# A change to a kernel

A Trainium2 kernel in raw Bass. Each change is traced through the code before it is run; then its result is given, and at the end why.

## The kernel

This version passes the check below.

~~~python
import concourse.bass as bass
from concourse import mybir
from contextlib import ExitStack
SELECTED = [5, 6, 8, 10, 14, 16, 18, 19, 20]
ROWS_SELECTED = 1000
TABLES = 26
GATHERED = [f for f in range(TABLES) if f not in SELECTED]
FEATURES = TABLES + 1
SLOT_FEATURES = [0] + [1 + f for f in GATHERED + SELECTED]
SHIFTS = (FEATURES + 1) // 2
P = 128
STRIPS = 4
def pair_places():
    seen, places = set(), []
    for slot in range(FEATURES):
        for shift in range(1, SHIFTS + 1):
            a, b = divmod(slot * FEATURES + slot + shift, FEATURES)
            if a >= FEATURES or (min(a, b), max(a, b)) in seen:
                places.append(None)
                continue
            seen.add((min(a, b), max(a, b)))
            low, high = sorted((SLOT_FEATURES[a], SLOT_FEATURES[b]))
            places.append(low * FEATURES - low * (low + 1) // 2 + high - low - 1)
    assert len(seen) == FEATURES * (FEATURES - 1) // 2
    return places
def build_tower(nc, dense_t, ids_gather, ids_select, tables, table_rows, w1_dense, w1_pairs, b1_cols,
                w2_rows, b2_cols, w3_cols, out):
    fp32 = mybir.dt.float32
    fp32r = mybir.dt.float32r
    int32 = mybir.dt.int32
    ALU = mybir.AluOpType
    ACT = mybir.ActivationFunctionType
    D, B = dense_t.shape
    H1 = w1_dense.shape[2]
    H2 = w2_rows.shape[2]
    M1, M2 = H1 // P, H2 // P
    CHUNKS = B // P
    COLS = P // STRIPS
    FOUR = STRIPS * FEATURES
    BLOCKS = 3
    PER_BLOCK = FEATURES // BLOCKS
    PAIR_P = PER_BLOCK * SHIFTS
    SQUARE = FEATURES + 1
    NG, NS = len(GATHERED), len(SELECTED)
    KS = table_rows.shape[2]
    GROUPS = -(-NG // 4)
    SIZES = [4] * (GROUPS - 3) + [NG - 4 * (GROUPS - 2) - 2, 4, 2]
    STARTS = [sum(SIZES[:g]) for g in range(GROUPS)]
    FILLS, FILL_COLS = 4, 8
    HALF_COLS = FILL_COLS // 2
    turns = [(c, g) for c in range(CHUNKS) for g in range(GROUPS)]
    index_of = {cg: n for n, cg in enumerate(turns)}
    FIRST_GRAM = 2 * GROUPS
    BEFORE_LAYER1 = 3
    assert GROUPS == BEFORE_LAYER1 + 2
    turned_by = [i if i < NS - 2 else FIRST_GRAM - 2 * (NS - 1 - i) for i in range(NS)]
    assert turned_by == sorted(turned_by)
    WARM_UP = 12
    RAW = 3
    ctx = ExitStack()
    with ctx:
        def sb(name, shape, dt=fp32):
            return ctx.enter_context(nc.sbuf_tensor(name, shape, dt))
        def pb(name, shape):
            return ctx.enter_context(nc.psum_tensor(name, shape, fp32))
        def sem(name):
            return ctx.enter_context(nc.semaphore(name))
        ids = sb("ids", [P, CHUNKS * NG], int32)
        ids_rep = sb("ids_rep", [P, RAW, B], int32)
        row_int = sb("row_int", [P, KS], int32)
        row_id = sb("row_id", [P, KS])
        minus_row_id = sb("minus_row_id", [P, KS])
        select = [sb(f"select{i}", [P, KS, B], fp32r) for i in range(2)]
        table = sb("table", [P, RAW, KS, D])
        table_hi = [sb(f"table_hi{i}", [P, KS, D], fp32r) for i in range(2)]
        table_lo = [sb(f"table_lo{i}", [P, KS, D], fp32r) for i in range(2)]
        rows = sb("rows", [P, 2, NG, D])
        feats = sb("feats", [D, B, FEATURES])
        dense = sb("dense", [D, B])
        products = sb("products", [FOUR, 2, FOUR, COLS])
        zeros = sb("zeros", [P, B], mybir.dt.bfloat16)
        distance = sb("distance", [P, B])
        pair_rows = sb("pair_rows", [PAIR_P, BLOCKS, P])
        ident = sb("ident", [P, P])
        w1d = sb("w1d", [D, 2, H1])
        w1d_sum = sb("w1d_sum", [D, H1])
        w1p = sb("w1p", [PAIR_P, BLOCKS, H1])
        w2 = sb("w2", [P, M1, H2])
        w3 = sb("w3", [P, M2])
        b1 = sb("b1", [P, M1])
        b2 = sb("b2", [P, M2])
        h1 = sb("h1", [P, M1, P])
        h2 = sb("h2", [P, M2, P])
        y = sb("y", [1, B])
        scratch = nc.dram_tensor("pairs_scratch", (SQUARE, FEATURES, P), fp32, kind="Internal").ap()
        turned = [pb(f"turned{i}", [D, 4, P]) for i in range(2)]
        gram = [pb(f"gram{i}", [P, FILL_COLS, P]) for i in range(2)]
        mlp = [pb(f"mlp{i}", [P, 4, P]) for i in range(2)]
        mlp_of = [mlp if c < CHUNKS - 1 else turned for c in range(CHUNKS)]
        looked_up = [gram[i // 2][:, 4 * (i % 2):4 * (i % 2) + 4, :].rearrange("p k n -> p (k n)")
                     for i in range(4)]
        ids_in = sem("ids_in")
        dense_in = sem("dense_in")
        ids_rep_in = [sem(f"ids_rep_in{i}") for i in range(RAW)]
        table_in = [sem(f"table_in{i}") for i in range(RAW)]
        w1d_in = sem("w1d_in")
        w1p_in = sem("w1p_in")
        w2_in = sem("w2_in")
        small_in = sem("small_in")
        ident_done = sem("ident_done")
        row_int_done = sem("row_int_done")
        row_id_done = sem("row_id_done")
        zeros_done = sem("zeros_done")
        zeros_out = sem("zeros_out")
        w1_summed = sem("w1_summed")
        gathered = [[sem(f"gathered{half}_{n}") for n in range(NG)] for half in range(2)]
        hi_done = sem("hi_done")
        lo_done = sem("lo_done")
        select_done = sem("select_done")
        distance_done = sem("distance_done")
        select_act = sem("select_act")
        table_used = sem("table_used")
        table_placed = sem("table_placed")
        group_turned = sem("group_turned")
        placed_act = sem("placed_act")
        placed_dve = sem("placed_dve")
        dense_placed = sem("dense_placed")
        fill_done = sem("fill_done")
        kept_act = sem("kept_act")
        kept_dve = sem("kept_dve")
        pairs_out = sem("pairs_out")
        pairs_in = [sem(f"pairs_in{j}") for j in range(BLOCKS)]
        last_strip_out = sem("last_strip_out")
        last_block_in = sem("last_block_in")
        layer1_done = sem("layer1_done")
        h1_act = sem("h1_act")
        h1_dve = sem("h1_dve")
        layer2_done = sem("layer2_done")
        h2_act = sem("h2_act")
        h2_dve = sem("h2_dve")
        layer3_done = sem("layer3_done")
        y_done = sem("y_done")
        out_stored = sem("out_stored")
        block = ctx.enter_context(nc.Block())
        def store_strip(engine, c, strip):
            own = slice(FEATURES * strip, FEATURES * (strip + 1))
            return engine.dma_start(scratch[0:FEATURES, :, strip * COLS:(strip + 1) * COLS],
                                    products[own, c % 2, own, :])
        def load_block(engine, j):
            source = bass.AP(scratch.tensor, (PER_BLOCK * j * (FEATURES + 1) + 1) * P,
                             [[(FEATURES + 1) * P, PER_BLOCK], [P, SHIFTS], [1, P]])
            return engine.dma_start(pair_rows[:, j, :], source)
        def keep_half(engine_copy, c, n, half):
            at = n * FILL_COLS + half * HALF_COLS
            return engine_copy(products[:, c % 2, :, at:at + HALF_COLS].rearrange("p q t -> p t q"),
                               gram[n % 2][0:FOUR, half * HALF_COLS:(half + 1) * HALF_COLS, 0:FOUR])
        def group_to_feats(engine_copy, n):
            c, g = turns[n]
            lo, size = STARTS[g] + 1, SIZES[g]
            return engine_copy(feats[:, c * P:(c + 1) * P, lo:lo + size].rearrange("d b f -> d f b"),
                               turned[n % 2][:, 0:size, :])
        def on_vector(n):
            return n >= FIRST_GRAM and n % 2 == 1
        def wait_placed(engine, n):
            engine.wait_ge(placed_act, sum(not on_vector(i) for i in range(n + 1)))
            if any(on_vector(i) for i in range(n + 1)):
                engine.wait_ge(placed_dve, sum(on_vector(i) for i in range(n + 1)))
        @block.sync
        def _(sp):
            sp.dma_start(ids[:, :], ids_gather).then_inc(ids_in, 16)
            for i in range(NS):
                everywhere = ids_select[i:i + 1, :].broadcast_to([P, B])
                if i >= RAW:
                    sp.wait_ge(lo_done, i - RAW + 1)
                    sp.wait_ge(select_done, (KS - 1) * (i - RAW + 1))
                    sp.wait_ge(select_act, i - RAW + 1)
                sp.dma_start(ids_rep[:, i % RAW, :], everywhere).then_inc(ids_rep_in[i % RAW], 16)
                sp.dma_start(table[:, i % RAW, :, :], table_rows[i]).then_inc(table_in[i % RAW], 16)
                if i == RAW:
                    sp.dma_start(dense[:, :], dense_t).then_inc(dense_in, 16)
            sp.dma_start(w1p[:, :, :], w1_pairs).then_inc(w1p_in, 16)
            sp.dma_start(w1d[:, :, :], w1_dense).then_inc(w1d_in, 16)
            sp.dma_start(w2[:, :, :], w2_rows).then_inc(w2_in, 16)
            sp.dma_start(b1[:, :], b1_cols).then_inc(small_in, 16)
            sp.dma_start(b2[:, :], b2_cols).then_inc(small_in, 16)
            sp.dma_start(w3[:, :], w3_cols).then_inc(small_in, 16)
            sp.wait_ge(zeros_done, 1)
            sp.dma_start(scratch[FEATURES, 0:SHIFTS, :],
                         zeros[0:SHIFTS, 0:2 * P].bitcast(fp32)).then_inc(zeros_out, 16)
            sp.wait_ge(zeros_out, 16)
            for c in range(CHUNKS):
                last = c == CHUNKS - 1
                if c >= 1:
                    for j in range(BLOCKS):
                        sp.wait_ge(pairs_in[j], 16 * c)
                sp.wait_ge(kept_act, FILLS * (c + 1))
                sp.wait_ge(kept_dve, FILLS * (c + 1))
                for strip in range(STRIPS - last):
                    store_strip(sp, c, strip).then_inc(pairs_out, 16)
                if c >= 1:
                    sp.wait_ge(layer1_done, 2 * c)
                sp.wait_ge(pairs_out, 16 * (STRIPS * (c + 1) - last))
                if last:
                    sp.wait_ge(last_strip_out, 16)
                for j in range(BLOCKS - last):
                    load_block(sp, j).then_inc(pairs_in[j], 16)
            sp.wait_ge(y_done, CHUNKS)
            sp.dma_start(out, y[:, :]).then_inc(out_stored, 16)
            sp.wait_ge(out_stored, 16)
        @block.gpsimd
        def _(pool):
            pool.iota(row_int[:, :], [[1, KS]], base=0, channel_multiplier=KS).then_inc(row_int_done, 1)
            pool.memset(ident[:, :], 0.0).then_inc(ident_done, 1)
            pool.wait_ge(ident_done, 1)
            pool.affine_select(out=ident[:, :], in_=ident[:, :], compare_op=ALU.not_equal, fill=1.0,
                               base=0, pattern=[[-1, P]], channel_multiplier=1).then_inc(ident_done, 1)
            pool.wait_ge(ids_in, 16)
            for c in range(CHUNKS):
                for n in range(NG):
                    if c >= 2 and n in STARTS:
                        pool.wait_ge(group_turned, index_of[c - 2, STARTS.index(n)] + 1)
                    col = c * NG + n
                    pool.indirect_dma_start(
                        rows[:, c % 2, n, :], None, tables[GATHERED[n]],
                        bass.IndirectOffsetOnAxis(ids[:, col:col + 1], 0)).then_inc(gathered[c % 2][n], 16)
            for j in range(BLOCKS):
                pool.wait_ge(pairs_in[j], 16 * (CHUNKS - 1))
            pool.wait_ge(kept_act, FILLS * CHUNKS)
            pool.wait_ge(kept_dve, FILLS * CHUNKS)
            store_strip(pool, CHUNKS - 1, STRIPS - 1).then_inc(last_strip_out, 16)
            pool.wait_ge(layer1_done, 2 * (CHUNKS - 1))
            pool.wait_ge(pairs_out, 16 * (STRIPS * CHUNKS - 1))
            pool.wait_ge(last_strip_out, 16)
            load_block(pool, BLOCKS - 1).then_inc(last_block_in, 16)
        @block.scalar
        def _(act):
            def split(i):
                act.wait_ge(table_in[i % RAW], 16 * (i // RAW + 1))
                if i >= 2:
                    act.wait_ge(table_used, i - 1)
                nc.scalar.copy(table_hi[i % 2][:, :, :], table[:, i % RAW, :, :]).then_inc(hi_done, 1)
            def select_last(i):
                act.wait_ge(ids_rep_in[i % RAW], 16 * (i // RAW + 1))
                if i >= 1:
                    act.wait_ge(select_act, i)
                nc.scalar.activation(distance[:, :], ids_rep[:, i % RAW, :], ACT.Abs,
                                     bias=minus_row_id[:, KS - 1:KS]).then_inc(distance_done, 1)
                act.wait_ge(distance_done, i + 1)
                nc.scalar.activation(select[i % 2][:, KS - 1, :], distance[:, :], ACT.Relu, bias=1.0,
                                     scale=-1.0).then_inc(select_act, 1)
            def place_dense():
                act.wait_ge(dense_in, 16)
                for c in range(CHUNKS):
                    now = slice(c * P, (c + 1) * P)
                    op = nc.scalar.copy(feats[:, now, 0].rearrange("d (t s) -> d t s", s=STRIPS),
                                        dense[:, now].rearrange("d (s t) -> d t s", s=STRIPS))
                op.then_inc(dense_placed, 1)
            def place_table(i):
                act.wait_ge(table_used, i + 1)
                nc.scalar.copy(feats[:, :, 1 + NG + i], looked_up[i % 4]).then_inc(table_placed, 1)
            def place_group(n):
                act.wait_ge(group_turned, n + 1)
                group_to_feats(nc.scalar.copy, n).then_inc(placed_act, 1)
            def keep(c):
                for n in range(FILLS):
                    act.wait_ge(fill_done, FILLS * c + n + 1)
                    if n == 0 and c >= 2:
                        act.wait_ge(pairs_out, 16 * STRIPS * (c - 1))
                    keep_half(nc.scalar.copy, c, n, 0).then_inc(kept_act, 1)
            def activate1(c):
                act.wait_ge(layer1_done, 2 * c + 1)
                for m in range(M1 // 2):
                    nc.scalar.activation(h1[:, m, :], mlp_of[c][0][:, m, :], ACT.Relu,
                                         bias=b1[:, m:m + 1]).then_inc(h1_act, 1)
            def activate2(c):
                act.wait_ge(layer2_done, 2 * c + 1)
                nc.scalar.activation(h2[:, 0, :], mlp[0][:, 0, :], ACT.Relu, bias=b2[:, 0:1]).then_inc(h2_act, 1)
            def keep_y(c):
                act.wait_ge(layer3_done, c + 1)
                nc.scalar.copy(y[0:1, c * P:(c + 1) * P], mlp[0][0:1, 0, :]).then_inc(y_done, 1)
            split(0)
            act.wait_ge(row_id_done, 2)
            select_last(0)
            split(1)
            select_last(1)
            for i in range(NS):
                place_table(i)
                if i + 2 < NS:
                    split(i + 2)
                for n in range(turned_by[i - 1] if i else 0, turned_by[i]):
                    place_group(n)
                if i + 2 < NS:
                    select_last(i + 2)
                if i == 4:
                    place_dense()
            keep(0)
            keep(1)
            act.wait_ge(small_in, 48)
            for c in range(2, CHUNKS):
                for g in range(GROUPS):
                    if g == BEFORE_LAYER1:
                        activate1(c - 2)
                    if g == BEFORE_LAYER1 + 1:
                        activate2(c - 2)
                    if not on_vector(index_of[c, g]):
                        place_group(index_of[c, g])
                keep_y(c - 2)
                keep(c)
            for c in range(CHUNKS - 2, CHUNKS):
                activate1(c)
                activate2(c)
                keep_y(c)
        @block.vector
        def _(dve):
            def make_select(i):
                dve.wait_ge(ids_rep_in[i % RAW], 16 * (i // RAW + 1))
                if i >= 2:
                    dve.wait_ge(table_used, i - 1)
                for k in range(KS - 1):
                    nc.vector.tensor_scalar(select[i % 2][:, k, :], ids_rep[:, i % RAW, :], row_id[:, k:k + 1],
                                            None, ALU.is_equal).then_inc(select_done, 1)
            def split(i):
                dve.wait_ge(hi_done, i + 1)
                nc.vector.tensor_tensor(table_lo[i % 2][:, :, :], table[:, i % RAW, :, :],
                                        table_hi[i % 2][:, :, :].bitcast(fp32), ALU.subtract).then_inc(lo_done, 1)
            def keep(c):
                for n in range(FILLS):
                    dve.wait_ge(fill_done, FILLS * c + n + 1)
                    if n == 0 and c >= 2:
                        dve.wait_ge(pairs_out, 16 * STRIPS * (c - 1))
                    keep_half(nc.vector.tensor_copy, c, n, 1).then_inc(kept_dve, 1)
            def place_group(n):
                dve.wait_ge(group_turned, n + 1)
                group_to_feats(nc.vector.tensor_copy, n).then_inc(placed_dve, 1)
            def rectify1(c):
                dve.wait_ge(layer1_done, 2 * c + 2)
                for m in range(M1 // 2, M1):
                    nc.vector.tensor_scalar(h1[:, m, :], mlp_of[c][1][:, m - M1 // 2, :], b1[:, m:m + 1], 0.0,
                                            ALU.add, ALU.max).then_inc(h1_dve, 1)
            def rectify2(c):
                dve.wait_ge(layer2_done, 2 * c + 2)
                nc.vector.tensor_scalar(h2[:, 1, :], mlp[1][:, 0, :], b2[:, 1:2], 0.0,
                                        ALU.add, ALU.max).then_inc(h2_dve, 1)
            nc.vector.memset(zeros[:, :], 0.0).then_inc(zeros_done, 1)
            dve.wait_ge(row_int_done, 1)
            nc.vector.tensor_copy(row_id[:, :], row_int[:, :]).then_inc(row_id_done, 1)
            nc.vector.tensor_scalar(minus_row_id[:, :], row_int[:, :], -1.0, None, ALU.mult).then_inc(row_id_done, 1)
            dve.wait_ge(row_id_done, 1)
            for i in range(NS):
                make_select(i)
                split(i)
            dve.wait_ge(w1d_in, 16)
            nc.vector.tensor_tensor(w1d_sum[:, :], w1d[:, 0, :], w1d[:, 1, :], ALU.add).then_inc(w1_summed, 1)
            keep(0)
            keep(1)
            dve.wait_ge(small_in, 48)
            for c in range(2, CHUNKS):
                for g in range(GROUPS):
                    if g == BEFORE_LAYER1:
                        rectify1(c - 2)
                    if g == BEFORE_LAYER1 + 1:
                        rectify2(c - 2)
                    if on_vector(index_of[c, g]):
                        place_group(index_of[c, g])
                keep(c)
            for c in range(CHUNKS - 2, CHUNKS):
                rectify1(c)
                rectify2(c)
        @block.tensor
        def _(pe):
            def look_up(i):
                pe.wait_ge(hi_done, i + 1)
                if i >= 4:
                    pe.wait_ge(table_placed, i - 3)
                for k in range(KS):
                    if k < KS - 1:
                        pe.wait_ge(select_done, (KS - 1) * i + k + 1)
                    else:
                        pe.wait_ge(select_act, i + 1)
                    nc.tensor.matmul(looked_up[i % 4], table_hi[i % 2][:, k, :], select[i % 2][:, k, :],
                                     start=(k == 0), stop=False)
                pe.wait_ge(lo_done, i + 1)
                for k in range(KS):
                    op = nc.tensor.matmul(looked_up[i % 4], table_lo[i % 2][:, k, :], select[i % 2][:, k, :],
                                          start=False, stop=(k == KS - 1))
                op.then_inc(table_used, 1)
            def turn(n):
                c, g = turns[n]
                if n >= 2:
                    wait_placed(pe, n - 2)
                for i in range(SIZES[g]):
                    pe.wait_ge(gathered[c % 2][STARTS[g] + i], 16 * (c // 2 + 1))
                    op = nc.tensor.transpose(turned[n % 2][:, i, :], rows[:, c % 2, STARTS[g] + i, :], ident[:, :])
                op.then_inc(group_turned, 1)
            def grams(c):
                wait_placed(pe, GROUPS * (c + 1) - 1)
                if c == 0:
                    pe.wait_ge(table_placed, NS)
                    pe.wait_ge(dense_placed, 1)
                for n in range(FILLS):
                    if FILLS * c + n >= 2:
                        pe.wait_ge(kept_act, FILLS * c + n - 1)
                        pe.wait_ge(kept_dve, FILLS * c + n - 1)
                    for k in range(FILL_COLS):
                        at = c * P + (n * FILL_COLS + k) * STRIPS
                        four = feats[:, at:at + STRIPS, :].rearrange("d s f -> d (s f)")
                        op = nc.tensor.matmul(gram[n % 2][0:FOUR, k, 0:FOUR], four, four, start=True, stop=True)
                    op.then_inc(fill_done, 1)
            def layer1(c, blocks):
                for k in blocks:
                    if k == 0:
                        if c == 0:
                            pe.wait_ge(w1_summed, 1)
                            pe.wait_ge(w1p_in, 16)
                            pe.wait_ge(w2_in, 16)
                            pe.wait_ge(small_in, 48)
                        elif c < CHUNKS - 1:
                            pe.wait_ge(y_done, c)
                        weights, moving = w1d_sum[:, :], dense[:, c * P:(c + 1) * P]
                    else:
                        if k == BLOCKS and c == CHUNKS - 1:
                            pe.wait_ge(last_block_in, 16)
                        else:
                            pe.wait_ge(pairs_in[k - 1], 16 * (c + 1))
                        weights, moving = w1p[:, k - 1, :], pair_rows[:, k - 1, :]
                    for m in range(M1):
                        op = nc.tensor.matmul(mlp_of[c][m // 2][:, m % 2, :], weights[:, m * P:(m + 1) * P], moving,
                                              start=(k == 0 and m % 2 == 0), stop=(k == BLOCKS),
                                              skip_group_check=True)
                        if k == BLOCKS and m % 2:
                            op.then_inc(layer1_done, 1)
            def layer2(c):
                HALF = M1 // 2
                if c == CHUNKS - 1:
                    pe.wait_ge(y_done, c)
                else:
                    pe.wait_ge(h1_act, HALF * (c + 1))
                for m in range(M2):
                    for k in range(M1):
                        if m == 0:
                            pe.wait_ge(h1_act if k < HALF else h1_dve, HALF * c + k % HALF + 1)
                        op = nc.tensor.matmul(mlp[m][:, 0, :], w2[:, k, m * P:(m + 1) * P], h1[:, k, :],
                                              start=(k == 0), stop=(k == M1 - 1))
                    op.then_inc(layer2_done, 1)
            def layer3(c):
                for k in range(M2):
                    pe.wait_ge(h2_act if k == 0 else h2_dve, c + 1)
                    op = nc.tensor.matmul(mlp[0][0:1, 0, :], w3[:, k:k + 1], h2[:, k, :],
                                          start=(k == 0), stop=(k == M2 - 1))
                op.then_inc(layer3_done, 1)
            pe.wait_ge(zeros_done, 1)
            for _ in range(WARM_UP):
                nc.tensor.matmul(mlp[1][:, :, :].rearrange("p m n -> p (m n)"), zeros[:, 0:P], zeros[:, :],
                                 start=True, stop=True)
            pe.wait_ge(ident_done, 2)
            for i in range(NS):
                look_up(i)
                for n in range(turned_by[i - 1] if i else 0, turned_by[i]):
                    turn(n)
            grams(0)
            grams(1)
            for c in range(2, CHUNKS):
                groups = [index_of[c, g] for g in range(GROUPS)]
                for n in groups[:BEFORE_LAYER1 - 1]:
                    turn(n)
                layer1(c - 2, [0])
                turn(groups[BEFORE_LAYER1 - 1])
                layer1(c - 2, range(1, BLOCKS + 1))
                turn(groups[BEFORE_LAYER1])
                layer2(c - 2)
                turn(groups[BEFORE_LAYER1 + 1])
                layer3(c - 2)
                grams(c)
            layer1(CHUNKS - 2, range(BLOCKS + 1))
            layer1(CHUNKS - 1, [0])
            layer2(CHUNKS - 2)
            layer3(CHUNKS - 2)
            layer1(CHUNKS - 1, range(1, BLOCKS + 1))
            layer2(CHUNKS - 1)
            layer3(CHUNKS - 1)
def kernel(**inputs):
    import numpy as np
    import concourse.bacc as bacc
    from concourse import mybir
    from concourse.bass_utils import run_bass_kernel_spmd
    w1 = np.asarray(inputs["W_top1"])
    w2 = np.asarray(inputs["W_top2"])
    x = np.asarray(inputs["r_dense_features"])
    ids = np.asarray(inputs["ids"])
    batch, d = x.shape
    n_pairs = FEATURES * (FEATURES - 1) // 2
    h1, h2 = w2.shape
    w1_places = np.stack([np.zeros_like(w1[0]) if row is None else w1[d + row] for row in pair_places()])
    ids_cts = ids.reshape(batch // P, STRIPS, P // STRIPS, TABLES).transpose(0, 2, 1, 3)
    ks = -(-ROWS_SELECTED // P)
    table_rows = np.stack([
        np.concatenate([np.asarray(inputs[f"tbl_{f}"]), np.zeros((ks * P - ROWS_SELECTED, d), np.float32)])
        for f in SELECTED]).reshape(len(SELECTED), P, ks, d)
    arrays = {
        "dense_t": x.T,
        "ids_gather": ids_cts[..., GATHERED].reshape(batch // P, P, -1).transpose(1, 0, 2).reshape(P, -1),
        "ids_select": ids_cts[..., SELECTED].reshape(batch, -1).T,
        "table_rows": table_rows,
        "w1_dense": np.stack([w1[0:d], w1[d + n_pairs:]], axis=1),
        "w1_pairs": w1_places.reshape(3, -1, h1).transpose(1, 0, 2),
        "b1": np.asarray(inputs["b_top1"]).reshape(h1 // P, P).T,
        "w2": w2.reshape(h1 // P, P, h2).transpose(1, 0, 2),
        "b2": np.asarray(inputs["b_top2"]).reshape(h2 // P, P).T,
        "w3": np.asarray(inputs["W_top3"]).reshape(h2 // P, P).T,
    }
    for f in GATHERED:
        arrays[f"tbl_{f}"] = np.asarray(inputs[f"tbl_{f}"])
    arrays = {f"in_{name}": np.ascontiguousarray(a) for name, a in arrays.items()}
    nc = bacc.Bacc("TRN2", target_bir_lowering=False, num_devices=1)
    aps = {name[3:]: nc.dram_tensor(name, a.shape, mybir.dt.from_np(a.dtype), kind="ExternalInput").ap()
           for name, a in arrays.items()}
    out = nc.dram_tensor("out", (1, batch), mybir.dt.float32, kind="ExternalOutput").ap()
    build_tower(nc, aps["dense_t"], aps["ids_gather"], aps["ids_select"],
                {f: aps[f"tbl_{f}"] for f in GATHERED}, aps["table_rows"], aps["w1_dense"], aps["w1_pairs"],
                aps["b1"], aps["w2"], aps["b2"], aps["w3"], out)
    result = run_bass_kernel_spmd(nc, [arrays], core_ids=[0])
    return result.results[0]["out"].reshape(batch, 1)
~~~

## The check

Each version is built for the chip and then run in the instruction-level simulator with its race detector on. The run must end, and the outputs must be finite and agree with the reference within bounds. A version can fail by a data race, a semaphore race, a deadlock, NaN or inf, wrong values, a read of memory that it has not written, or a refusal by the build. The simulator fills memory that was never written with NaN and refuses most reads of bytes that still belong to an earlier tile.

## Change 1, to the kernel above

~~~diff
--- before.py
+++ after.py
@@ -96,7 +96,6 @@
         turned = [pb(f"turned{i}", [D, 4, P]) for i in range(2)]
         gram = [pb(f"gram{i}", [P, FILL_COLS, P]) for i in range(2)]
         mlp = [pb(f"mlp{i}", [P, 4, P]) for i in range(2)]
-        mlp_of = [mlp if c < CHUNKS - 1 else turned for c in range(CHUNKS)]
         looked_up = [gram[i // 2][:, 4 * (i % 2):4 * (i % 2) + 4, :].rearrange("p k n -> p (k n)")
                      for i in range(4)]
         ids_in = sem("ids_in")
@@ -141,6 +140,10 @@
         layer3_done = sem("layer3_done")
         y_done = sem("y_done")
         out_stored = sem("out_stored")
+        def layer1_place(c, m):
+            return mlp[m % 2][:, m // 2, :] if c < CHUNKS - 1 else looked_up[m][:, 0:P]
+        def layer1_tiles_done(c, m):
+            return M1 * c + (M1 - 1 + m % 2 if c < CHUNKS - 1 else m + 1)
         block = ctx.enter_context(nc.Block())
         def store_strip(engine, c, strip):
             own = slice(FEATURES * strip, FEATURES * (strip + 1))
@@ -154,13 +157,19 @@
             at = n * FILL_COLS + half * HALF_COLS
             return engine_copy(products[:, c % 2, :, at:at + HALF_COLS].rearrange("p q t -> p t q"),
                                gram[n % 2][0:FOUR, half * HALF_COLS:(half + 1) * HALF_COLS, 0:FOUR])
+        def last_columns(engine_copy, quarter):
+            count = HALF_COLS // 2
+            at = (FILLS - 1) * FILL_COLS + quarter * count
+            held = gram[(FILLS - 1) % 2][0:FOUR, HALF_COLS:HALF_COLS + count, 0:FOUR] if quarter == 2 else \
+                gram[FILLS % 2][0:FOUR, 0:count, 0:FOUR]
+            return engine_copy(products[:, (CHUNKS - 1) % 2, :, at:at + count].rearrange("p q t -> p t q"), held)
         def group_to_feats(engine_copy, n):
             c, g = turns[n]
             lo, size = STARTS[g] + 1, SIZES[g]
             return engine_copy(feats[:, c * P:(c + 1) * P, lo:lo + size].rearrange("d b f -> d f b"),
                                turned[n % 2][:, 0:size, :])
         def on_vector(n):
-            return n >= FIRST_GRAM and n % 2 == 1
+            return n >= FIRST_GRAM and turns[n][1] % 2 == 1
         def wait_placed(engine, n):
             engine.wait_ge(placed_act, sum(not on_vector(i) for i in range(n + 1)))
             if any(on_vector(i) for i in range(n + 1)):
@@ -193,12 +202,12 @@
                 if c >= 1:
                     for j in range(BLOCKS):
                         sp.wait_ge(pairs_in[j], 16 * c)
-                sp.wait_ge(kept_act, FILLS * (c + 1))
+                sp.wait_ge(kept_act, FILLS * (c + 1) + last)
                 sp.wait_ge(kept_dve, FILLS * (c + 1))
                 for strip in range(STRIPS - last):
                     store_strip(sp, c, strip).then_inc(pairs_out, 16)
                 if c >= 1:
-                    sp.wait_ge(layer1_done, 2 * c)
+                    sp.wait_ge(layer1_done, M1 * c)
                 sp.wait_ge(pairs_out, 16 * (STRIPS * (c + 1) - last))
                 if last:
                     sp.wait_ge(last_strip_out, 16)
@@ -225,10 +234,10 @@
                         bass.IndirectOffsetOnAxis(ids[:, col:col + 1], 0)).then_inc(gathered[c % 2][n], 16)
             for j in range(BLOCKS):
                 pool.wait_ge(pairs_in[j], 16 * (CHUNKS - 1))
-            pool.wait_ge(kept_act, FILLS * CHUNKS)
+            pool.wait_ge(kept_act, FILLS * CHUNKS + 1)
             pool.wait_ge(kept_dve, FILLS * CHUNKS)
             store_strip(pool, CHUNKS - 1, STRIPS - 1).then_inc(last_strip_out, 16)
-            pool.wait_ge(layer1_done, 2 * (CHUNKS - 1))
+            pool.wait_ge(layer1_done, M1 * (CHUNKS - 1))
             pool.wait_ge(pairs_out, 16 * (STRIPS * CHUNKS - 1))
             pool.wait_ge(last_strip_out, 16)
             load_block(pool, BLOCKS - 1).then_inc(last_block_in, 16)
@@ -263,14 +272,17 @@
                 group_to_feats(nc.scalar.copy, n).then_inc(placed_act, 1)
             def keep(c):
                 for n in range(FILLS):
-                    act.wait_ge(fill_done, FILLS * c + n + 1)
+                    act.wait_ge(fill_done, 2 * (FILLS * c + n) + 1)
                     if n == 0 and c >= 2:
                         act.wait_ge(pairs_out, 16 * STRIPS * (c - 1))
                     keep_half(nc.scalar.copy, c, n, 0).then_inc(kept_act, 1)
+                if c == CHUNKS - 1:
+                    act.wait_ge(fill_done, 2 * FILLS * CHUNKS + 1)
+                    last_columns(nc.scalar.copy, 3).then_inc(kept_act, 1)
             def activate1(c):
-                act.wait_ge(layer1_done, 2 * c + 1)
-                for m in range(M1 // 2):
-                    nc.scalar.activation(h1[:, m, :], mlp_of[c][0][:, m, :], ACT.Relu,
+                for m in range(0, M1, 2):
+                    act.wait_ge(layer1_done, layer1_tiles_done(c, m))
+                    nc.scalar.activation(h1[:, m, :], layer1_place(c, m), ACT.Relu,
                                          bias=b1[:, m:m + 1]).then_inc(h1_act, 1)
             def activate2(c):
                 act.wait_ge(layer2_done, 2 * c + 1)
@@ -325,17 +337,20 @@
                                         table_hi[i % 2][:, :, :].bitcast(fp32), ALU.subtract).then_inc(lo_done, 1)
             def keep(c):
                 for n in range(FILLS):
-                    dve.wait_ge(fill_done, FILLS * c + n + 1)
+                    dve.wait_ge(fill_done, 2 * (FILLS * c + n + 1))
                     if n == 0 and c >= 2:
                         dve.wait_ge(pairs_out, 16 * STRIPS * (c - 1))
-                    keep_half(nc.vector.tensor_copy, c, n, 1).then_inc(kept_dve, 1)
+                    if c == CHUNKS - 1 and n == FILLS - 1:
+                        last_columns(nc.vector.tensor_copy, 2).then_inc(kept_dve, 1)
+                    else:
+                        keep_half(nc.vector.tensor_copy, c, n, 1).then_inc(kept_dve, 1)
             def place_group(n):
                 dve.wait_ge(group_turned, n + 1)
                 group_to_feats(nc.vector.tensor_copy, n).then_inc(placed_dve, 1)
             def rectify1(c):
-                dve.wait_ge(layer1_done, 2 * c + 2)
-                for m in range(M1 // 2, M1):
-                    nc.vector.tensor_scalar(h1[:, m, :], mlp_of[c][1][:, m - M1 // 2, :], b1[:, m:m + 1], 0.0,
+                for m in range(1, M1, 2):
+                    dve.wait_ge(layer1_done, layer1_tiles_done(c, m))
+                    nc.vector.tensor_scalar(h1[:, m, :], layer1_place(c, m), b1[:, m:m + 1], 0.0,
                                             ALU.add, ALU.max).then_inc(h1_dve, 1)
             def rectify2(c):
                 dve.wait_ge(layer2_done, 2 * c + 2)
@@ -404,8 +419,13 @@
                     for k in range(FILL_COLS):
                         at = c * P + (n * FILL_COLS + k) * STRIPS
                         four = feats[:, at:at + STRIPS, :].rearrange("d s f -> d (s f)")
-                        op = nc.tensor.matmul(gram[n % 2][0:FOUR, k, 0:FOUR], four, four, start=True, stop=True)
-                    op.then_inc(fill_done, 1)
+                        moved = k - 3 * HALF_COLS // 2 if (c, n) == (CHUNKS - 1, FILLS - 1) else -2
+                        if moved == 0:
+                            pe.wait_ge(kept_act, FILLS * (c + 1) - 1)
+                        place = gram[n % 2][0:FOUR, k, 0:FOUR] if moved < 0 else gram[(n + 1) % 2][0:FOUR, moved, 0:FOUR]
+                        op = nc.tensor.matmul(place, four, four, start=True, stop=True)
+                        if (k + 1) % HALF_COLS == 0 or moved == -1:
+                            op.then_inc(fill_done, 1)
             def layer1(c, blocks):
                 for k in blocks:
                     if k == 0:
@@ -416,6 +436,9 @@
                             pe.wait_ge(small_in, 48)
                         elif c < CHUNKS - 1:
                             pe.wait_ge(y_done, c)
+                        else:
+                            pe.wait_ge(kept_act, FILLS * CHUNKS + 1)
+                            pe.wait_ge(kept_dve, FILLS * CHUNKS)
                         weights, moving = w1d_sum[:, :], dense[:, c * P:(c + 1) * P]
                     else:
                         if k == BLOCKS and c == CHUNKS - 1:
@@ -424,21 +447,20 @@
                             pe.wait_ge(pairs_in[k - 1], 16 * (c + 1))
                         weights, moving = w1p[:, k - 1, :], pair_rows[:, k - 1, :]
                     for m in range(M1):
-                        op = nc.tensor.matmul(mlp_of[c][m // 2][:, m % 2, :], weights[:, m * P:(m + 1) * P], moving,
-                                              start=(k == 0 and m % 2 == 0), stop=(k == BLOCKS),
-                                              skip_group_check=True)
-                        if k == BLOCKS and m % 2:
+                        clears = k == 0 and (m < 2 or c == CHUNKS - 1)
+                        op = nc.tensor.matmul(layer1_place(c, m), weights[:, m * P:(m + 1) * P], moving,
+                                              start=clears, stop=(k == BLOCKS), skip_group_check=True)
+                        if k == BLOCKS:
                             op.then_inc(layer1_done, 1)
             def layer2(c):
-                HALF = M1 // 2
                 if c == CHUNKS - 1:
                     pe.wait_ge(y_done, c)
                 else:
-                    pe.wait_ge(h1_act, HALF * (c + 1))
+                    pe.wait_ge(h1_act, M1 // 2 * (c + 1))
                 for m in range(M2):
                     for k in range(M1):
                         if m == 0:
-                            pe.wait_ge(h1_act if k < HALF else h1_dve, HALF * c + k % HALF + 1)
+                            pe.wait_ge(h1_dve if k % 2 else h1_act, M1 // 2 * c + k // 2 + 1)
                         op = nc.tensor.matmul(mlp[m][:, 0, :], w2[:, k, m * P:(m + 1) * P], h1[:, k, :],
                                               start=(k == 0), stop=(k == M1 - 1))
                     op.then_inc(layer2_done, 1)
~~~

### Trace

1. The diff, hunk by hunk.
- `mlp_of` is removed; the last chunk's layer 1 leaves `turned`.
- `layer1_place` puts tile m in `mlp[m % 2][:, m // 2, :]`, or in `looked_up[m][:, 0:P]` for the last chunk; `layer1_tiles_done` gives the `layer1_done` thresholds.
- `last_columns` copies two columns out of `gram[1]` (quarter 2) or `gram[0]` (quarter 3); `on_vector` now goes by group parity.
- Sync and GpSimd: `kept_act` thresholds +1 on the last chunk, `layer1_done` thresholds `M1 * c`.
- Scalar `keep`: new `fill_done` thresholds and one added copy; `activate1` takes even m.
- Vector `keep`: new thresholds, quarter 2 on the last fill; `rectify1` takes odd m.
- `grams`: `fill_done` goes up per half fill, columns 6 and 7 of the very last fill move to `gram[0]`.
- `layer1`: new waits, places, start flags, one increment per tile; `layer2`: waits by parity.

2. Numbers. NG = 17, GROUPS = 5, SIZES = [4, 4, 3, 4, 2], FIRST_GRAM = 10, HALF_COLS = 4. `looked_up[i]` is 4·128 = 512 columns and is copied to `feats[:, :, 1 + NG + i]`, so B = 512 and CHUNKS = 4. `m // 2` indexed a two-entry list in the passing code, which gives M1 = 4. Each `gram` is 8·128·4 = 4096 bytes per partition, two banks: columns 0-3 in bank A, 4-7 in bank B. Each `turned` and `mlp` is one bank. The total is 2 + 4 + 2 = 8 banks, so all are aligned.

3. `fill_done` counts. An ordinary fill increments at k = 3 and k = 7. Fill f = 4c + n gives 2f + 1 and 2f + 2. Scalar waits 2f + 1 and reads bank A while TensorE writes bank B; Vector waits 2f + 2 and reads bank B while TensorE has moved to the other `gram`. For f = 15, `moved = k - 6`: k = 3 gives 31, k = 5 (`moved == -1`) gives 32, k = 7 gives 33. Scalar's added wait is 2·4·4 + 1 = 33. Vector waits 32 and reads `gram[1]` columns 4:6 into `at` = 24 + 4 = 28..29; Scalar reads `gram[0]` columns 0:2 into 30..31. All 32 columns of `products` are written. The increments sit on matmuls, which the Trainium skill page "PSUM — Partial Sum Buffer" says complete in program order.

4. The moved columns. k = 6, 7 of f = 15 write `gram[0]` bank A, last read by Scalar for f = 14. `pe.wait_ge(kept_act, FILLS * (c + 1) - 1)` is 15, the count after that copy. Vector for f = 14 reads `gram[0]` bank B, another bank. The overwrite is ordered.

5. `kept_act` totals 17; sync waits 16 + 1 and GpSimd 17. `kept_dve` totals 16. `layer1_done` totals 16; sync waits 4c, which covers every matmul of layer 1 of chunk c − 1 before `pair_rows` is reloaded. All thresholds are reachable.

6. Layer 1 for c < 3. Tiles 0 and 2 share `mlp[0]`, tiles 1 and 3 share `mlp[1]`. `clears` is true for m = 0, 1 at k = 0; tiles 2 and 3 find cleared bits in other columns and overwrite, the idiom the same page gives for two groups in one bank. Scalar waits 4c + 3 (tile 2 complete, last write to `mlp[0]`), Vector 4c + 4. Each engine reads one bank only. For c = 3 each tile has its own bank, each starts, and the thresholds are 13..16. Before k = 0 TensorE waits `kept_act` 17 and `kept_dve` 16, so all `gram` reads are complete. For c < 3 `layer2` waits `h1_act` ≥ 2(c + 1) before writing `mlp[0]`, and passes `h1_dve` ≥ 2c + 2 at m = 0, k = 3 before writing `mlp[1]`. `layer1(c)` waits `y_done` ≥ c, which follows `layer3`, which waited `h2_dve`. Those close.

7. `on_vector`. Chunk 2 has n = 10..14, g = 0..4: Vector takes 11 and 13, as before. Chunk 3 has n = 15..19: before, Vector took 15, 17, 19; now it takes g = 1, 3, that is n = 16 and 18, and Scalar takes 15, 17, 19. Does bank `turned[n % 2]` stay exclusive? `turn(n)` calls `wait_placed(pe, n - 2)`, which counts both engines up to n − 2, and `place_group(n)` waits `group_turned` ≥ n + 1. For n = 17: Scalar count through 15 is 14, Vector count 2. The bank reuse is ordered, and `grams(3)` waits `wait_placed(pe, 19)`: 16 and 4.

8. Deadlock in chunk 3. TensorE: turn 15, turn 16, `layer1(1, [0])` (needs `y_done` ≥ 1), turn 17, `layer1(1, 1..3)`, turn 18, `layer2(1)`, turn 19, `layer3(1)`, `grams(3)`. Scalar: place 15, place 17, `activate1(1)`, `activate2(1)`, place 19, `keep_y(1)`, `keep(3)`. Vector: place 16, `rectify1(1)`, place 18, `rectify2(1)`, `keep(3)`. Turn 18 needs place 16; turn 19 needs place 17; both come before anything that waits on later TensorE work. `layer1(1, 1..3)` needs `pairs_in` ≥ 32, which needs `layer1_done` ≥ 4 from chunk 2's trip. No cycle forms.

9. The tail. TensorE: `layer1(2)`, `layer1(3, [0])`, `layer2(2)`, `layer3(2)`, `layer1(3, 1..3)`, `layer2(3)`, `layer3(3)`. `layer1(3, [0])` waits on `keep(3)`, which both engines run before `activate1(2)` and `rectify1(2)` and which needs only `grams(3)` and `pairs_out` ≥ 128 (chunk 1's stores). `layer1(2)` needs `pairs_in` ≥ 48, loaded after `layer1_done` ≥ 8. Sync's last trip needs `layer1_done` ≥ 12. All are met.

10. `h1` reuse. `activate1(c)` writes `h1` after `layer1_done` from a matmul later than `layer2(c - 1)`; for c = 3 the threshold 13 comes from `layer1(3, 1..3)`, after `layer2(2)` and `layer3(2)`. `layer2` at k waits Scalar for even k, Vector for odd, count 2c + k // 2 + 1, matching the writers. During c = 3 Scalar reads `gram[0]` bank A at 13 while TensorE writes tiles 1..3 in the other three banks; Vector reads bank B at 14. No bank is shared.

11. `feats` writes of neighbouring groups by two engines interleave in address but touch disjoint features. `products` columns 24..27 and 30..31 (Scalar) and 28..29 (Vector) are disjoint. The slot was last read by chunk 1's stores, covered by `pairs_out` ≥ 128 on both engines. `rectify2(3)` and `activate2(3)` are unchanged, and `layer2(3)` writes `mlp[1]` after `rectify2(2)` through `y_done` ≥ 3.

12. No fault was found. The riskiest new access is the pair of moved matmuls into `gram[0]` bank A, closed by `pe.wait_ge(kept_act, FILLS * (c + 1) - 1)`, followed by the last chunk's layer 1 in the `gram` banks, closed by the waits for 17 and 16. The version should pass.

Verdict before the run: it passes the check (chance of passing: 88 in 100).

### Result

The version passed the check.

## Why change 1 passed

A near version failed with a data race:

~~~text
PsumBankConflict: PSUM bank conflict (core 0): Activation READ(mlp0) and the earlier DVE READ(mlp0) both use PSUM bank 6, partitions 0-31, and nothing orders them: the earlier instruction is DVE instruction #86 and engine Activation is only synchronized with DVE instructions through #82.
[cut]
~~~

From that version to this one (the hunks that bear on the fault; 3 others are left out):

~~~diff
--- before.py
+++ after.py
@@ -142,7 +142,7 @@
         out_stored = sem("out_stored")
         def layer1_place(c, m):
-            return mlp[m // 2][:, m % 2, :] if c < CHUNKS - 1 else looked_up[m][:, 0:P]
+            return mlp[m % 2][:, m // 2, :] if c < CHUNKS - 1 else looked_up[m][:, 0:P]
         def layer1_tiles_done(c, m):
-            return M1 * c + (m | 1 if c < CHUNKS - 1 else m) + 1
+            return M1 * c + (M1 - 1 + m % 2 if c < CHUNKS - 1 else m + 1)
         block = ctx.enter_context(nc.Block())
         def store_strip(engine, c, strip):
@@ -444,5 +448,5 @@
                         weights, moving = w1p[:, k - 1, :], pair_rows[:, k - 1, :]
                     for m in range(M1):
-                        clears = k == 0 and (m % 2 == 0 or c == CHUNKS - 1)
+                        clears = k == 0 and (m < 2 or c == CHUNKS - 1)
                         op = nc.tensor.matmul(layer1_place(c, m), weights[:, m * P:(m + 1) * P], moving,
                                               start=clears, stop=(k == BLOCKS), skip_group_check=True)
@@ -453,5 +457,5 @@
                     pe.wait_ge(y_done, c)
                 else:
-                    pe.wait_ge(h1_dve, M1 // 2 * c + 1)
+                    pe.wait_ge(h1_act, M1 // 2 * (c + 1))
                 for m in range(M2):
                     for k in range(M1):
~~~

The deciding rule comes from the Trainium skill page "PSUM — Partial Sum Buffer": two engines on one bank and quadrant collide, reads against reads included, whatever the columns. The message applies the same rule.

The change gives even m to ScalarE (`range(0, M1, 2)`) and odd m to VectorE (`range(1, M1, 2)`). Each `mlp[i]` is 4·128·4 = 2048 bytes, one bank. The near version kept `mlp[m // 2][:, m % 2, :]`, so tiles 0 and 1 both lay in `mlp[0]`, read by two engines with nothing between them. The message shows it: "Activation READ(mlp0) and the earlier DVE READ(mlp0) both use PSUM bank 6". DVE #86 is likely `rectify1` at m = 1; the ScalarE read is likely `activate1` at m = 0. In the original kernel the same placement was safe because each engine read one whole `mlp_of[c][i]`.

This version uses `mlp[m % 2][:, m // 2, :]`: in layer 1 of every chunk but the last, ScalarE reads `mlp[0]`, VectorE `mlp[1]`. The thresholds `M1 - 1 + m % 2` give 4c + 3 and 4c + 4, after the last write to each bank. `clears` with `m < 2` starts each bank once. For those chunks `layer2` waits `h1_act` ≥ 2(c + 1) before overwriting `mlp[0]`. A chip run: not run.

The trace in hindsight. The forecast was right. Step 6 decided it: "Each engine reads one bank only", with thresholds 4c + 3 and 4c + 4 and one start per bank. 

Step 12 ranked the moved `gram[0]` matmuls as the riskiest access; the near run points first to the layer-1 placement in `mlp`, closed in step 6. Step 2 inferred M1 = 4, B = 512 and bank alignment from the code, since the input shapes are not printed; the message's bank 6 for `mlp0` fits that layout. The pass settles the step 7 parity change and the step 8 deadlock question for the simulator only.

To carry over. When a change re-splits PSUM evacuation between ScalarE and VectorE, map every tile to its bank and check that each bank is read by one engine unless a semaphore orders the two. Then recount the thresholds so that each reader waits for the last matmul into its bank.
